# Expert phase: row gathers issued one block further ahead, with a longer slot table and an extra gather before the first block

A Trainium2 kernel in raw Bass, reviewed for correctness before it was run.

## The reference

~~~python
import numpy as np
import jax
import jax.numpy as jnp
def _softmax(x, axis=-1):
    return jax.nn.softmax(x, axis=axis)
def _gelu(x):
    return jax.nn.gelu(x, approximate=True)
def _silu(x):
    return jax.nn.silu(x)
def _sigmoid(x):
    return jax.nn.sigmoid(x)
def _layernorm(x, axis=-1, eps=1e-05):
    m = jnp.mean(x, axis=axis, keepdims=True)
    v = jnp.var(x, axis=axis, keepdims=True)
    return (x - m) / jnp.sqrt(v + eps)
def _scatter_add(tgt, idx, src, axis=0):
    return tgt.at[idx].add(src)
def _segment_sum(src, seg, n):
    return jax.ops.segment_sum(src, seg, n)
kernel_name = 'mk_seq_postln_d1_jaxref_r4_32d902'
def setup_inputs(seed: int=0):
    np.random.seed(seed)
    _w = jnp.asarray
    def _L0_attn_setup():
        import jax, jax.numpy as jnp
        import numpy as np
        B, N, D_IN, D_OUT, HEADS = (4, 1024, 256, 256, 16)
        D_HEAD = D_OUT // HEADS
        key = jax.random.key(seed)
        ks = jax.random.split(key, 5)
        x = jax.random.normal(ks[0], (B, N, D_IN), dtype=jnp.float32)
        s_in = 1.0 / np.sqrt(D_IN)
        s_out = 1.0 / np.sqrt(D_OUT)
        Wq = jax.random.normal(ks[1], (D_IN, D_OUT), dtype=jnp.float32) * s_in
        Wk = jax.random.normal(ks[2], (D_IN, D_OUT), dtype=jnp.float32) * s_in
        Wv = jax.random.normal(ks[3], (D_IN, D_OUT), dtype=jnp.float32) * s_in
        Wo = jax.random.normal(ks[4], (D_OUT, D_OUT), dtype=jnp.float32) * s_out
        bo = jnp.zeros((D_OUT,), dtype=jnp.float32)
        return {'x': x, 'Wq': Wq, 'Wk': Wk, 'Wv': Wv, 'Wo': Wo, 'bo': bo}
    _L0_attn_in = _L0_attn_setup()
    def _L0_ffn_setup():
        import jax, jax.numpy as jnp
        import numpy as np
        TOP_K = 2
        CAP_FACTOR = 1.25
        def _gelu(x):
            return 0.5 * x * (1.0 + jnp.tanh(jnp.sqrt(2.0 / jnp.pi) * (x + 0.044715 * x ** 3)))
        key = jax.random.key(seed)
        ks = jax.random.split(key, 6)
        B, S, D, F, E = (4, 512, 256, 1024, 8)
        return {'hidden_states': jax.random.normal(ks[0], (B, S, D), dtype=jnp.float32), 'wr': jax.random.normal(ks[1], (E, D), dtype=jnp.float32) * 0.02, 'w1': jax.random.normal(ks[2], (E, D, F), dtype=jnp.float32) * 0.02, 'b1': jnp.zeros((E, F), dtype=jnp.float32), 'w2': jax.random.normal(ks[3], (E, F, D), dtype=jnp.float32) * 0.02, 'b2': jnp.zeros((E, D), dtype=jnp.float32)}
    _L0_ffn_in = _L0_ffn_setup()
    _d = {'L0_attn_x': _L0_attn_in['x'], 'L0_attn_Wq': _L0_attn_in['Wq'], 'L0_attn_Wk': _L0_attn_in['Wk'], 'L0_attn_Wv': _L0_attn_in['Wv'], 'L0_attn_Wo': _L0_attn_in['Wo'], 'L0_attn_bo': _L0_attn_in['bo'], 'L0_ffn_wr': _L0_ffn_in['wr'], 'L0_ffn_w1': _L0_ffn_in['w1'], 'L0_ffn_b1': _L0_ffn_in['b1'], 'L0_ffn_w2': _L0_ffn_in['w2'], 'L0_ffn_b2': _L0_ffn_in['b2']}
    _x0 = _d['L0_attn_x']
    _d['L0_attn_x'] = jax.random.normal(jax.random.fold_in(jax.random.key(seed), 1), (16, 1024, 256), dtype=_x0.dtype)
    del _x0
    return _d
def reference(L0_attn_x, L0_attn_Wq, L0_attn_Wk, L0_attn_Wv, L0_attn_Wo, L0_attn_bo, L0_ffn_wr, L0_ffn_w1, L0_ffn_b1, L0_ffn_w2, L0_ffn_b2):
    def _L0_attn_ref(x, Wq, Wk, Wv, Wo, bo):
        import jax, jax.numpy as jnp
        import numpy as np
        B, N, D_IN, D_OUT, HEADS = (4, 1024, 256, 256, 16)
        D_HEAD = D_OUT // HEADS
        q = jax.nn.softmax(jnp.einsum('bni,io->bno', x, Wq), axis=-1)
        k = jax.nn.softmax(jnp.einsum('bni,io->bno', x, Wk), axis=-2)
        v = jnp.einsum('bni,io->bno', x, Wv)
        scale = 1.0 / np.sqrt(D_HEAD).astype(np.float32)
        ctx = jnp.einsum('bnd,bne->bde', k, v) * scale
        y = jnp.einsum('bnd,bde->bne', q, ctx) / jnp.float32(D_OUT)
        return jnp.einsum('bnd,de->bne', y, Wo) + bo
    def _L0_ffn_ref(hidden_states, wr, w1, b1, w2, b2):
        import jax, jax.numpy as jnp
        import numpy as np
        TOP_K = 2
        CAP_FACTOR = 1.25
        def _gelu(x):
            return 0.5 * x * (1.0 + jnp.tanh(jnp.sqrt(2.0 / jnp.pi) * (x + 0.044715 * x ** 3)))
        B, S, D = hidden_states.shape
        E = wr.shape[0]
        x = hidden_states.reshape(-1, D)
        T = x.shape[0]
        logits = x @ wr.T
        vals, idx = jax.lax.top_k(logits, TOP_K)
        sparse = jnp.full((T, E), -jnp.inf, dtype=logits.dtype)
        sparse = sparse.at[jnp.arange(T)[:, None], idx].set(vals)
        gating = jax.nn.softmax(sparse, axis=-1)
        cap = max(8, int(max(1, T * TOP_K // E) * CAP_FACTOR))
        mask = (idx[:, :, None] == jnp.arange(E)).any(axis=1)
        pos = jnp.cumsum(mask.astype(jnp.int32), axis=0) - 1
        keep = mask & (pos < cap)
        slot = jnp.where(keep, pos, cap)
        e_grid = jnp.broadcast_to(jnp.arange(E)[None, :], (T, E))
        t_grid = jnp.broadcast_to(jnp.arange(T)[:, None], (T, E))
        dispatch = jnp.full((E, cap + 1), T, dtype=jnp.int32)
        dispatch = dispatch.at[e_grid, slot].set(t_grid)[:, :cap]
        x_pad = jnp.concatenate([x, jnp.zeros((1, D), x.dtype)], axis=0)
        g_pad = jnp.concatenate([gating, jnp.zeros((1, E), gating.dtype)], axis=0)
        xg = x_pad[dispatch]
        h = _gelu(jnp.einsum('ecd,edf->ecf', xg, w1) + b1[:, None, :])
        y = jnp.einsum('ecf,efd->ecd', h, w2) + b2[:, None, :]
        g = g_pad[dispatch, jnp.arange(E)[:, None]]
        wy = y * g[..., None]
        out = jax.ops.segment_sum(wy.reshape(-1, D), dispatch.reshape(-1), num_segments=T + 1)[:T]
        return out.reshape(B, S, D)
    x = L0_attn_x
    x = _layernorm(x + _L0_attn_ref(x, L0_attn_Wq, L0_attn_Wk, L0_attn_Wv, L0_attn_Wo, L0_attn_bo), axis=-1)
    x = _layernorm(x + _L0_ffn_ref(x, L0_ffn_wr, L0_ffn_w1, L0_ffn_b1, L0_ffn_w2, L0_ffn_b2), axis=-1)
    return x
_drawn_inputs = setup_inputs
def setup_inputs(seed=0):
    import zlib
    import numpy as np
    out = dict(_drawn_inputs(seed))
    spreads = {'L0_attn_bo': (0.0, 0.1), 'L0_ffn_b1': (0.0, 0.306), 'L0_ffn_b2': (0.0, 0.1)}
    factors = {'L0_attn_Wq': 8.0, 'L0_attn_Wk': 8.0, 'L0_attn_Wv': 8.0, 'L0_attn_Wo': 8.0}
    for name, (base, spread) in spreads.items():
        noise = np.random.default_rng([zlib.crc32(name.encode()), seed]).standard_normal(out[name].shape)
        drawn = base * np.exp(spread * noise) if base else spread * noise
        out[name] = jnp.asarray(drawn.astype(out[name].dtype))
    for name, factor in factors.items():
        out[name] = (out[name] * factor).astype(out[name].dtype)
    return out
~~~

## The kernel before

This version passed the check below.

Parts that the change does not touch are left out, as marked.

~~~python
import numpy as np
import concourse.bass as bass
from concourse import mybir
from contextlib import ExitStack
def build(nc, x, x_t, wq, wk, wv_t, wo, wo_t, bo, bo_t, wr_t, w1, b1_t, w2, b2, out):
    F = mybir.dt.float32
    R = mybir.dt.float32r
    I = mybir.dt.int32
    ALU = mybir.AluOpType
    ACT = mybir.ActivationFunctionType
    X = mybir.AxisListType.X
    NB, N, D = x.shape
    E, _, FF = w1.shape
    P = 128
    T = NB * N
    TILES = N // P
    PAIRS = TILES // 2
    DK = D // P
    FT = FF // P
    CAP = max(8, int(T * 2 // E * 1.25))
    BLK = 256
    UNITS = 4
    BT = BLK // P
    MINI = 4
    CLOSED = NB - 3
    TCOLS = MINI * BT + E * CAP // P + 2 * BT
    SLOTS = TCOLS * P
    EC = CAP // P
    BLOCKS = CAP // BLK
    HEADS = 16
    CTX_SCALE = 1.0 / float(np.sqrt(D // HEADS)) / D
    EPS = 1e-5
    DROPPED = float(2 ** 23)
    assert FT == 2 * UNITS and CAP % BLK == 0 and NB % 2 == 0 and E % 2 == 0 and TILES == 8 and DK == 2 and FT == 8
    x_rows = x.rearrange("b (p t) d -> b p (t d)", t=TILES)
    xt_rows = x_t.rearrange("b (k p) n -> b p k n", p=P)
    x1_dram = nc.dram_tensor("x1_rows", (T + BLK, D), F, kind="Internal").ap()
    EW = 4
    table_dram = nc.dram_tensor("slot_table", (SLOTS, EW), I, kind="Internal").ap()
    stage_dram = nc.dram_tensor("stage", ((E * BLOCKS + 2) * BLK, D), F, kind="Internal").ap()
    x1_store = x1_dram[0:T, :].rearrange("(b p t) d -> b p (t d)", p=P, t=TILES)
    out_dram = out.rearrange("b n d -> (b n) d")
    out_store = out.rearrange("b (p t) d -> b p (t d)", t=TILES)
    table_rows = table_dram.rearrange("(p c) w -> p (c w)", p=P)
    outer = ExitStack()
    with outer:
        def sem(name):
            return outer.enter_context(nc.semaphore(name))
        def sems(name, n):
            return [sem(f"{name}{i}") for i in range(n)]
        apart = sem("apart")
        def wait_apart(eng, which, value):
            eng.wait_ge(which, value)
            eng.sem_inc(apart, 1)
        def keep(name, shape, dt=F):
            return outer.enter_context(nc.sbuf_tensor(name, shape, dt))
        ident = keep("ident", [P, P])
        keep("ahead", [P, 16])
        w_raw = keep("w_raw", [P, 2 * DK * FF])
        w_hi = [keep("w_hi0", [P, 2 * DK * FF], R), None]
        w_lo = [keep("w_lo0", [P, 2 * DK * FF], R), None]
        keep("behind", [P, 16])
        b1_sb = keep("b1_sb", [P, E * FT])
        plan = keep("plan", [P, 32], I)
        mini_table = keep("mini_table", [P, MINI * BT, EW], I)
        table_in = keep("table_in", [P, E * EC + 2 * BT, EW], I)
        rows = keep("rows", [P, BT, D])
        rows_second = keep("rows_second", [P, BT, D])
        y_raw = keep("y_raw", [P, BT, D])
        base = keep("base", [P, BT, D])
        mini_last = keep("mini_last", [P, BT, D])
        W1 = DK * FF
        w_loaded = sem("w_loaded")
        w_split = sem("w_split")
        bias_loaded = sem("bias_loaded")
        gathered, first_gathered = sem("gathered"), sem("first_gathered")
        attention_left = sem("attention_left")
        ENGINES = 5
        program = outer.enter_context(nc.Block())
        def interleaved(row, k):
            return row.rearrange("p (i k) -> p k i", k=DK)[:, k, :]
        def load_expert(sp, e):
            sp.dma_start(w_raw[:, 0:W1].rearrange("p (k f) -> p k f", k=DK),
                         w1[e, :, :].rearrange("(p k) f -> p k f", p=P)).then_inc(w_loaded, 16)
            sp.dma_start(w_raw[:, W1:2 * W1].rearrange("p (k d) -> p k d", k=FT),
                         w2[e, :, :].rearrange("(k p) d -> p k d", p=P)).then_inc(w_loaded, 16)
        with ExitStack() as phase:
            def sb(name, shape, dt=F):
                return phase.enter_context(nc.sbuf_tensor(name, shape, dt))
            def ps(name, shape):
                return phase.enter_context(nc.psum_tensor(name, shape, F))
            DX = D + E
# ... lines 93 to 125 left out
            score = sb("score", [P, TILES, E])
            pick = sb("pick", [P, 2, TILES, E])
            top = sb("top", [P, 2, TILES])
            best = sb("best", [P, TILES])
# ... lines 130 to 141 left out
            where = [sb(f"where{i}", [P, 2, TILES], I) for i in range(2)]
            entry = [sb(f"entry{i}", [P, 2, TILES, EW], I) for i in range(2)]
            leads = sb("leads", [P, 2, TILES], I)
            blocks_f = sb("blocks_f", [P, 2 * E + 1])
            counts = sb("counts", [P, E])
            pad_entries = sb("pad_entries", [P, TCOLS, EW], I)
            zero_rows = sb("zero_rows", [P, D])
            mini_rows = sb("mini_rows", [P, MINI * BT, D])
            mini_b2 = sb("mini_b2", [P, D])
            mini_hi, mini_lo = sb("mini_hi", [P, DK, BLK], R), sb("mini_lo", [P, DK, BLK], R)
            mini_part = sb("mini_part", [P, MINI * BT])
            mini_stats, mini_mv = sb("mini_stats", [P, BT, 6]), sb("mini_mv", [P, BT, 2])
            mini_rstd, mini_mean = sb("mini_rstd", [P, BT]), sb("mini_mean", [P, BT])
# ... lines 155 to 162 left out
            mini_flat = xt_raw[:, :].rearrange("p (n t d) -> p n t d", t=BT, d=D)
            mini_y = [mini_flat[:, n, :, :] for n in range(MINI - 2)] + [mini_last]
            flat = lambda w: w[:, :, :].rearrange("p k d -> p (k d)")[:, 0:2 * BLK]
            mini_h_hi = [flat(w) for w in (wk_hi, wq_hi, wvo_hi, g_hi)]
# ... lines 167 to 227 left out
            def _(sp):
# ... lines 229 to 257 left out
                for t in range(BT):
                    sp.dma_start(x1_dram[T + t * P:T + (t + 1) * P, :], zero_rows[:, :]).then_inc(pads_stored, 16)
                load_expert(sp, 0)
                sp.dma_start(b1_sb[:, :], b1_t).then_inc(bias_loaded, 16)
# ... lines 262 to 273 left out
                def body(pair, u, x_left=True, xt_left=True, second=False, mini=False):
# ... lines 275 to 284 left out
                    if mini:
# ... lines 286 to 288 left out
                        sp.dma_start(mini_table[:, :, :].rearrange("p c w -> p (c w)"),
                                     table_rows[:, 0:MINI * BT * EW]).then_inc(mini_table_loaded, 16)
                    if xt_left:
                        sp.wait_ge(xt_lo_done, b + 3)
# ... lines 293 to 308 left out
                for u in range(2):
                    sp.wait_ge(entries_written[u], 16 * 2 * TILES * (NB // 2))
                sp.dma_start(table_in[:, :, :].rearrange("p c w -> p (c w)"),
                             table_rows[:, MINI * BT * EW:]).then_inc(rest_loaded, 16)
                for half in range(2):
                    store_alone(NB - 1, half)
# ... lines 315 to 322 left out
            def _(pool):
# ... lines 324 to 335 left out
                made(nc.gpsimd.iota(ints[:, 0, :], pattern=[[-1, E]], base=E, channel_multiplier=0))
                made(nc.gpsimd.iota(ints[:, 1, :], pattern=[[CAP, E]], base=MINI * BLK, channel_multiplier=0))
                for u in range(2):
                    for c in range(2):
# ... lines 340 to 344 left out
                made(nc.gpsimd.memset(mini_rows[:, :, :], 0.0))
                made(nc.gpsimd.tensor_scalar(slot_end[:, :], slot_next[:, :], float(CAP), None, ALU.add))
                nc.gpsimd.memset(minus_half[:, :], -0.5).then_inc(consts_made, 1)
                nc.gpsimd.memset(zero_rows[:, :], 0.0).then_inc(pads_made, 1)
                made(nc.gpsimd.memset(pad_entries[:, :, :], 0))
                for w in range(2):
                    made(nc.gpsimd.iota(pad_entries[:, :, w].rearrange("p (a t) -> p a t", t=BT), pattern=[[0, TCOLS // BT], [P, BT]], base=T, channel_multiplier=1))
                nc.gpsimd.memset(leads[:, :, :], 0).then_inc(pads_made, 1)
                def norm_chain(b):
# ... lines 354 to 373 left out
                EARLY = 3
                AHEAD = 2
# ... lines 376 to 378 left out
                def mini_put(n):
                    wait_apart(pool, mini_y_done, n + 1)
                    for t in range(BT):
                        pool.indirect_dma_start(
                            out=out_dram, out_offset=bass.IndirectOffsetOnAxis(ap=mini_table[:, n * BT + t, 0:1], axis=0),
                            in_=mini_y[n][:, t, :], in_offset=None,
                            bounds_check=T - 1, oob_is_err=False).then_inc(mini_put_done, 16)
                def scatter(b, u, tiles):
                    for t in tiles:
                        for c in range(2):
                            pool.indirect_dma_start(
                                out=table_dram, out_offset=bass.IndirectOffsetOnAxis(ap=where[u][:, c, t:t + 1], axis=0),
                                in_=entry[u][:, c, t, :], in_offset=None,
                                bounds_check=SLOTS - 1, oob_is_err=False).then_inc(entries_written[u], 16)
                pool.wait_ge(pads_stored, 16 * (1 + BT))
                def body(pair, u, first, last):
# ... lines 395 to 417 left out
                    if isinstance(b, int) and b == CLOSED + 1:
                        wait_apart(pool, mini_table_loaded, 16)
                        for c in range(MINI * BT):
                            pool.indirect_dma_start(
                                out=mini_rows[:, c, :], out_offset=None, in_=x1_dram[0:CLOSED * N, :],
                                in_offset=bass.IndirectOffsetOnAxis(ap=mini_table[:, c, 0:1], axis=0),
                                bounds_check=CLOSED * N - 1, oob_is_err=False).then_inc(mini_gathered, 16)
                        return
# ... lines 426 to 442 left out
                wait_apart(pool, rest_loaded, 16)
                for block, dst, landed in ((0, rows, first_gathered), (1, rows_second, gathered)):
                    for t in range(BT):
                        pool.indirect_dma_start(
                            out=dst[:, t, :], out_offset=None, in_=x1_dram,
                            in_offset=bass.IndirectOffsetOnAxis(ap=table_in[:, block * BT + t, 0:1], axis=0)).then_inc(landed, 16)
                pool.wait_ge(mini_put_done, 16 * BT * (MINI - 2))
                pool.sem_inc(attention_left, 1)
            @program.scalar
            def _(act):
# ... lines 453 to 592 left out
                for g in range(UNITS):
                    mini_unit(3, g)
                act.wait_ge(mini_gathered, 16 * MINI * BT)
                nc.scalar.activation(base[:, :, :], mini_rows[:, (MINI - 1) * BT:, :], ACT.Copy).then_inc(mini_base_done, 1)
                act.wait_ge(mini_base_done, 1)
                act.sem_inc(attention_left, 1)
            @program.vector
            def _(dve):
                V = nc.vector
# ... lines 602 to 652 left out
                ROUTE_STEPS = 25
                def router(b, u, state):
# ... lines 655 to 684 left out
                    def address(pair, scattered):
# ... lines 686 to 701 left out
                        for c in range(2):
                            V.scalar_tensor_tensor(entry[u][:, c, :, 3].bitcast(F), slot_f[:, 1 - c, :], DROPPED, leads[:, c, :],
                                                   ALU.is_ge, ALU.is_ge)
                        V.scalar_tensor_tensor(where[u][:, :, :], slot_p[:, :, :], float(TCOLS), slot_c[:, :, :], ALU.mult, ALU.add)
                    def gates():
                        gate = entry[u][:, :, :, 2].bitcast(F)
# ... lines 708 to 726 left out
                def body(pair, u, first, last):
                    b = pair * 2 + u
                    prev = pair if u == 1 else pair - 1
                    more = not last
                    split_next = not (isinstance(pair, int) and pair == NB // 2 - 1)
# ... lines 732 to 807 left out
                def close_slots():
                    V.tensor_scalar(closed[:, 0:1], slot_next[:, 0:1], float(MINI * BLK), None, ALU.max).then_inc(closed_step, 1)
                    dve.wait_ge(closed_step, 1)
                    V.tensor_tensor(closed[:, 1:2], closed[:, 0:1], slot_next[:, 0:1], ALU.subtract).then_inc(closed_step, 1)
# ... lines 812 to 893 left out
                def plan_sums():
# ... lines 895 to 897 left out
                    plan_next(V.tensor_copy(plan[:, 0:2 * E + 1], blocks_f[:, :]))
                for n in range(1, MINI):
                    mini_add_up(n - 1)
                    mini_unit(n, 0)
                    mini_unit(n, 1)
                    mini_unit(n, 2)
                    mini_unit(n, 3)
                    if n < MINI - 1:
                        mini_split_lo(n + 1)
                    mini_finish(n - 1)
# ... lines 908 to 910 left out
                    elif n == 2:
                        plan_blocks(13, 17)
                    else:
                        plan_blocks(17, BLOCKS)
                        plan_sums()
                    mini_sum(n)
                dve.wait_ge(mini_y_raw_done, MINI)
                dve.wait_ge(w_split, 2)
                dve.sem_inc(attention_left, 1)
            @program.tensor
            def _(pe):
# ... lines 922 to 969 left out
                def body(pair, u, first, last):
# ... lines 971 to 985 left out
                    def context(j):
                        if j == 0:
                            pe.wait_ge(x_loaded[u], 64 * (pair + 1))
                            if first:
                                pe.wait_ge(wvo_split, 2)
                            else:
                                pe.wait_ge(r_done, TILES * b)
                        pe.wait_ge(kt_done, PAIRS * b + j + 1)
# ... lines 994 to 1000 left out
                    def transpose_q(j):
                        if j == 0:
                            pe.wait_ge(q_exp_done, TILES * (b + 1))
                        if j >= 2:
                            pe.wait_ge(qt_lo_done, PAIRS * b + j - 1)
                        else:
                            pe.wait_ge(kt_done, PAIRS * b + j + 3)
                        for i in range(2):
# ... lines 1009 to 1068 left out
                def mini_rows_turned(n):
                    if n == 0:
                        pe.wait_ge(mini_gathered, 16 * MINI * BT)
                        pe.wait_ge(qt_lo_done, PAIRS * NB - 1)
                    else:
                        pe.wait_ge(mini_lo_done, n)
                    for k in range(DK):
# ... lines 1076 to 1095 left out
                def mini_down(n, g):
                    pe.wait_ge(mini_h_lo_done, n * UNITS + g + 1)
                    if g == 0:
                        if n == 0:
                            pe.wait_ge(qt_lo_done, PAIRS * NB)
                        else:
                            pe.wait_ge(mini_y_raw_done, n)
                    for f in (2 * g, 2 * g + 1):
# ... lines 1104 to 1133 left out
                batches(pe, body)
                for n in range(MINI):
                    for g in range(UNITS):
                        mini_up(n, g)
                    if n == 0:
                        rank(NB - 1)
                    mini_down(n, 0)
                    if n < MINI - 1:
                        mini_rows_turned(n + 1)
                    for g in range(1, UNITS):
                        mini_down(n, g)
                pe.wait_ge(mini_h_used, MINI * UNITS)
                pe.sem_inc(attention_left, 1)
        with ExitStack() as phase:
            def sb(name, shape, dt=F):
                return phase.enter_context(nc.sbuf_tensor(name, shape, dt))
            def ps(name, shape):
                return phase.enter_context(nc.psum_tensor(name, shape, F))
            w_hi[1] = sb("w_hi1", [P, 2 * DK * FF], R)
            w_lo[1] = sb("w_lo1", [P, 2 * DK * FF], R)
            TCOLS = E * EC
            table = sb("table", [P, BT + TCOLS + 2 * BT, EW], I)
            pick_idx, base_idx, put_idx = (sb(f"{n}_idx", [P, BT], I) for n in ("pick", "base", "put"))
            gate = sb("gate", [P, BT, 2])
            part = sb("part", [P, BT])
            stats = sb("stats_b", [P, BT, 6])
            mean_var = sb("mean_var_b", [P, BT, 2])
            rstd, mean, minus_half = sb("rstd_b", [P, BT]), sb("mean_b", [P, BT]), sb("minus_half_b", [P, BT])
            sb("spare", [P, 32])
            xt_hi, xt_lo = sb("bt_hi", [P, DK, BLK], R), sb("bt_lo", [P, DK, BLK], R)
            h_hi = sb("h_hi", [P, UNITS, 2 * BLK], R)
            h_lo = sb("h_lo", [P, UNITS, 2 * BLK], R)
            b2_sb = sb("b2_sb", [P, E * D])
            y = sb("y", [P, BT, D])
            x4 = sb("x4", [P, BLK // 32, D // 4])
            h_ps = ps("h_ps", [P, UNITS, 2 * BLK])
            y_ps = ps("y_ps", [P, BT, D])
            t_ps = ps("tb_ps", [P, 2 * BLK])
            table_padded = sem("table_padded")
            idx_ready = sem("idx_ready")
            put_done, put_ready = sem("put_done"), sem("put_ready")
            stored, first_stored = sem("stored"), sem("first_stored")
            x4_loaded, first_turned = sem("x4_loaded"), sem("first_turned")
            base_done, base_loaded = sem("base_done"), sem("base_loaded")
            var_done, root_done = sem("var_done"), sem("root_done")
            sum_step, pick_ready, base_ready, gate_ready = sem("sum_step"), sem("pick_ready"), sem("base_ready"), sem("gate_ready")
            xt_ready, bt_hi_done, bt_lo_done = sem("xt_ready"), sem("bt_hi_done"), sem("bt_lo_done")
            h_ready, gelu_done, h_hi_done, h_lo_done, h_used = (
                sem("h_ready"), sem("gelu_done"), sem("h_hi_done"), sem("h_lo_done"), sem("h_used"))
            y_raw_done, y_done, b2_loaded = sem("y_raw_done"), sem("y_done"), sem("b2_loaded")
            STEPS = 6
            def blocks_of(eng, e):
                return (eng.value_load(plan[0:1, bass.ds(e, 1)], min_val=5, max_val=BLOCKS),
                        eng.value_load(plan[0:1, bass.ds(e + E, 1)], min_val=0, max_val=(E - 1) * BLOCKS))
            def all_blocks(eng):
                return eng.value_load(plan[0:1, 2 * E:2 * E + 1], min_val=5 * E, max_val=E * BLOCKS)
# ... lines 1190 to 1196 left out
            def column(n, w):
                return table[:, bass.ds(n * BT, BT), w]
            @program.sync
            def _(sp):
                def block_of(n):
                    return stage_dram[bass.ds(n * BLK, BLK), :]
                def store_rows(n, src, done):
                    sp.dma_start(block_of(n).rearrange("(t p) d -> p t d", p=P), src[:, :, :]).then_inc(done, 16)
# ... lines 1205 to 1213 left out
                sp.wait_ge(first_gathered, 16 * BT)
                store_rows(0, rows, first_stored)
                sp.wait_ge(gathered, 16 * BT)
                store_rows(1, rows_second, stored)
                load_x4(1)
                sp.wait_ge(first_stored, 16)
                total = all_blocks(sp)
                with sp.Fori(0, total) as n:
                    load_base(n)
                    sp.wait_ge(gathered, 16 * BT * (n + 2))
                    store_rows(n + 2, rows, stored)
                    wait_apart(sp, xt_ready, n + 1)
                    load_x4(n + 2)
                sp.wait_ge(x4_loaded, 64 * (total + 1))
                wait_apart(sp, put_done, 16 * BT * (total + 1) + 16)
            @program.gpsimd
            def _(pool):
                G = nc.gpsimd
                pool.wait_ge(attention_left, ENGINES)
                G.tensor_copy(table[:, 0:BT, :], mini_table[:, (MINI - 1) * BT:, :]).then_inc(table_padded, 1)
                G.tensor_copy(table[:, BT:BT + EC, :], table_in[:, 0:EC, :]).then_inc(table_padded, 1)
                G.memset(minus_half[:, :], -0.5).then_inc(table_padded, 1)
                pool.wait_ge(table_padded, 3)
                def gather(n):
                    pool.wait_ge(stored, 16 * (n - 1))
                    wait_apart(pool, pick_ready, n - 1)
                    for t in range(BT):
                        pool.indirect_dma_start(
                            out=rows[:, t, :], out_offset=None, in_=x1_dram,
                            in_offset=bass.IndirectOffsetOnAxis(ap=pick_idx[:, t:t + 1], axis=0)).then_inc(gathered, 16)
                def root(n):
                    pool.wait_ge(var_done, n + 1)
                    G.tensor_tensor(rstd[:, :], rstd[:, :], minus_half[:, :], ALU.pow).then_inc(root_done, 1)
                def take_up_sums(n):
                    pool.wait_ge(base_done, 16 * (n + 1))
                    wait_apart(pool, base_ready, n + 1)
                    for t in range(BT):
                        pool.indirect_dma_start(
                            out=base[:, t, :], out_offset=None, in_=out_dram,
                            in_offset=bass.IndirectOffsetOnAxis(ap=base_idx[:, t:t + 1], axis=0),
                            bounds_check=T - 1, oob_is_err=False).then_inc(base_loaded, 16)
                def put(n, unit=None):
                    wait_apart(pool, y_done, n + 1)
                    if unit is not None:
                        wait_apart(pool, h_used, n * UNITS + unit)
                    for t in range(BT):
                        pool.indirect_dma_start(
                            out=out_dram, out_offset=bass.IndirectOffsetOnAxis(ap=put_idx[:, t:t + 1], axis=0),
                            in_=y[:, t, :], in_offset=None,
                            bounds_check=T - 1, oob_is_err=False).then_inc(put_done, 16)
                G.iota(put_idx[:, :], pattern=[[P, BT]], base=T, channel_multiplier=1).then_inc(table_padded, 1)
                pool.wait_ge(y_raw_done, 1)
                wait_apart(pool, table_padded, 4)
                pool.indirect_dma_start(
                    out=out_dram, out_offset=bass.IndirectOffsetOnAxis(ap=put_idx[:, 0:1], axis=0),
                    in_=y[:, 0, :], in_offset=None,
                    bounds_check=T - 1, oob_is_err=False).then_inc(put_done, 16)
                for t in range(BT):
                    pool.indirect_dma_start(
                        out=out_dram, out_offset=bass.IndirectOffsetOnAxis(ap=mini_table[:, (MINI - 2) * BT + t, 0:1], axis=0),
                        in_=mini_last[:, t, :], in_offset=None,
                        bounds_check=T - 1, oob_is_err=False).then_inc(mini_put_done, 16)
                def lay_table(e):
                    before = pool.value_load(plan[0:1, E + e:E + e + 1], min_val=5 * e, max_val=e * BLOCKS)
                    cols = EC + 2 * BT if e == E - 1 else EC
                    G.tensor_copy(table[:, bass.ds(before * BT + BT, cols), :],
                                  table_in[:, e * EC:e * EC + cols, :]).then_inc(table_padded, 1)
                    pool.wait_ge(table_padded, 4 + e)
                pool.wait_ge(first_stored, 16)
                def first_body(n, lays=()):
                    root(n)
                    put(n)
                    gather(n + 2)
                    for e in lays:
                        lay_table(e)
                    pool.wait_ge(put_done, 16 * BT * (n + 1) + 16)
                    take_up_sums(n)
                def body(n, lays=(None, None)):
                    root(n)
                    take_up_sums(n)
                    if lays[0] is not None:
                        lay_table(lays[0])
                    put(n, 1)
                    gather(n + 2)
                    if lays[1] is not None:
                        lay_table(lays[1])
                def expert(e):
                    blocks, before = blocks_of(pool, e)
                    first_body(before)
                    with pool.Fori(1, blocks) as block:
                        body(before + block)
                first_body(0, (1, 2))
                body(1, (3, 4))
                body(2, (5, 6))
                body(3, (7, None))
                blocks, _ = blocks_of(pool, 0)
                pool.wait_ge(mini_put_done, 16 * BT * (MINI - 1))
                with pool.Fori(4, blocks) as block:
                    body(block)
                expert(1)
                with pool.Fori(1, E // 2) as half:
                    for eu in range(2):
                        expert(half * 2 + eu)
                total = all_blocks(pool)
                root(total)
                put(total)
                pool.wait_ge(gathered, 16 * BT * (total + 1))
            @program.scalar
            def _(act):
                def split_hi():
                    nc.scalar.activation(xt_hi[:, :, :].rearrange("p k n -> p (k n)"), t_ps[:, :], ACT.Copy).then_inc(bt_hi_done, 1)
                act.wait_ge(attention_left, ENGINES)
                act.wait_ge(first_turned, 1)
                split_hi()
                act.dma_start(b2_sb[:, :], b2.rearrange("(a e) d -> a (e d)", a=1).broadcast_to([P, E * D])).then_inc(b2_loaded, 16)
                load_expert(act, 1)
                def body(n, e, eu, load=False):
                    for g in range(UNITS):
                        wait_apart(act, h_ready, n * UNITS + g + 1)
                        for i in range(2):
                            half = h_ps[:, g, i * BLK:(i + 1) * BLK]
                            nc.scalar.activation(half, half, ACT.Gelu_apprx_tanh,
                                                 bias=b1_sb[:, bass.ds(e * FT + 2 * g + i, 1)]).then_inc(gelu_done, 1)
                        act.wait_ge(gelu_done, n * FT + 2 * g + 2)
                        nc.scalar.activation(h_hi[:, g, :], h_ps[:, g, :], ACT.Copy).then_inc(h_hi_done, 1)
# ... lines 1339 to 1347 left out
                    body(before + 4, e, eu, load)
                    with act.Fori(5, blocks) as block:
                        body(before + block, e, eu)
                with act.Fori(0, E // 2 - 1) as half:
                    for eu in range(2):
                        expert(half * 2 + eu, eu, True)
                for eu in range(2):
                    expert(E - 2 + eu, eu, False)
            @program.vector
            def _(dve):
                V = nc.vector
                dve.wait_ge(attention_left, ENGINES)
                V.memset(y[:, :, :], 0.0).then_inc(y_raw_done, 1)
                def split_lo(n):
                    dve.wait_ge(bt_hi_done, n + 1)
                    V.tensor_tensor(xt_lo[:, :, :].rearrange("p k n -> p (k n)"), t_ps[:, :],
                                    xt_hi[:, :, :].rearrange("p k n -> p (k n)").bitcast(F), ALU.subtract).then_inc(bt_lo_done, 1)
                def pick(n):
                    dve.wait_ge(gathered, 16 * BT * (n - 1))
                    V.tensor_copy(pick_idx[:, :], column(n + 1, 0)).then_inc(pick_ready, 1)
                def turn_rows(n):
                    dve.wait_ge(x4_loaded, 64 * n)
                    V.transpose(t_ps[:, :].rearrange("p (b g i) -> p b g i", b=DK, i=32),
                                x4[:, :, :].rearrange("p g (i b) -> p b g i", b=DK)).then_inc(xt_ready, 1)
                def gates(n):
                    V.tensor_copy(gate[:, :, :], table[:, bass.ds(n * BT, BT), 2:4].bitcast(F)).then_inc(gate_ready, 1)
                    dve.wait_ge(gate_ready, n + 1)
                    V.tensor_scalar(part[:, :], gate[:, :, 1], -1.0, 1.0, ALU.mult, ALU.add).then_inc(put_ready, 1)
                def add_up(n):
                    dve.wait_ge(y_raw_done, n + 1)
                    dve.wait_ge(put_ready, n + 1)
                    if not (isinstance(n, int) and n == 0):
                        dve.wait_ge(base_loaded, 16 * BT * n)
                    for t in range(BT):
                        ins = V.scalar_tensor_tensor(y_raw[:, t, :], y_raw[:, t, :], gate[:, t, 0:1], base[:, t, :],
                                                     ALU.mult, ALU.add)
                    ins.then_inc(sum_step, 1)
# ... lines 1385 to 1410 left out
                split_lo(0)
                dve.wait_ge(table_padded, 4)
                gates(0)
                CH = 2 * DK * FF // 8
                def split_piece(e, eu, piece):
                    cols = slice(piece * CH, (piece + 1) * CH)
                    dve.wait_ge(w_loaded, 32 * (e + 2))
                    V.tensor_copy(w_hi[1 - eu][:, cols], w_raw[:, cols]).then_inc(w_split, 1)
                    dve.wait_ge(w_split, 3 + e * 16 + piece * 2)
                    V.tensor_tensor(w_lo[1 - eu][:, cols], w_raw[:, cols], w_hi[1 - eu][:, cols].bitcast(F),
                                    ALU.subtract).then_inc(w_split, 1)
                def body(n, e, eu, turn=None, split=False):
                    late = turn == 1
                    if split and late:
                        split_piece(e, eu, 2)
                    if not late:
                        add_up(n)
                        base_of(n)
                        spread(n)
                    for g in range(UNITS):
                        dve.wait_ge(h_hi_done, n * UNITS + g + 1)
                        V.tensor_tensor(h_lo[:, g, :], h_ps[:, g, :], h_hi[:, g, :].bitcast(F), ALU.subtract).then_inc(h_lo_done, 1)
                        if late and g == 1:
                            add_up(n)
                            base_of(n)
                            spread(n)
                        if g == UNITS - 2:
                            turn_rows(n + 1)
                        if g == (2 if late else 0):
                            factors(n)
                            finish_rows(n)
                        if g == UNITS - 1:
                            if split and not late:
                                split_piece(e, eu, 2 * turn)
                            split_lo(n + 1)
                            if e == 0 and turn == 3:
                                dve.wait_ge(table_padded, 4 + E - 1)
                            pick(n + 2)
                            gates(n + 1)
                            if split:
                                split_piece(e, eu, 2 * turn + 1)
                    dve.wait_ge(y_done, n + 1)
                    if e == 0 and turn == 0:
                        dve.wait_ge(b2_loaded, 16)
                    wait_apart(dve, h_used, (n + 1) * UNITS)
                    V.tensor_tensor(y_raw[:, :, :], y_ps[:, :, :],
                                    b2_sb[:, bass.ds(e * D, D)].rearrange("p (a d) -> p a d", a=1).broadcast_to([P, BT, D]),
                                    ALU.add).then_inc(y_raw_done, 1)
                def expert(half, eu, last):
                    e = half * 2 + eu
                    blocks, before = blocks_of(dve, e)
                    for turn in range(4):
                        body(before + turn, e, eu, turn, not last)
                    with dve.Fori(4, blocks) as block:
                        body(before + block, e, eu)
                for e in range(E):
                    expert(e // 2, e % 2, e == E - 1)
                total = all_blocks(dve)
                add_up(total)
                spread(total)
                factors(total)
                finish_rows(total)
            @program.tensor
            def _(pe):
                pe.wait_ge(attention_left, ENGINES)
                pe.wait_ge(first_gathered, 16 * BT)
                for k in range(DK):
                    for t in range(BT):
                        c = k * BLK + t * P
                        ins = nc.tensor.transpose(t_ps[:, c:c + P], interleaved(rows[:, t, :], k), ident[:, :])
                ins.then_inc(first_turned, 1)
                def between(half, eu):
                    wait_apart(pe, w_split, 2 + 16 * (half * 2 + eu))
# ... lines 1484 to 1521 left out
def kernel(L0_attn_x, L0_attn_Wq, L0_attn_Wk, L0_attn_Wv, L0_attn_Wo, L0_attn_bo,
# ... lines 1523 to 1526 left out
    NB, N, D = x.shape
    P, TILES = 128, N // 128
    E, FF = L0_ffn_b1.shape
# ... lines 1530 to 1541 left out
    args = [nc.dram_tensor(f"in_{n}", a.shape, mybir.dt.from_np(a.dtype), kind="ExternalInput").ap() for n, a in arrays.items()]
    out = nc.dram_tensor("out", (NB, N, D), mybir.dt.float32, kind="ExternalOutput").ap()
# ... lines 1544 to 1547 left out
~~~

## The change

The change moves the indirect gather of token rows one block earlier in the expert pipeline, so that rows are in SBUF well before the Sync engine stages them to DRAM. Block 2 is now gathered in a prologue straight from `table_in`, and each trip `n` then gathers block `n + 3` from indices that the Vector engine picks in the same trip. The slot table and its padding grow by one block to cover the longer look-ahead. The waits on `pick_ready`, `table_padded` and the final `gathered` count shift to match.

~~~diff
--- before.py
+++ after.py
@@ -22,9 +22,9 @@
     UNITS = 4
     BT = BLK // P
     MINI = 4
     CLOSED = NB - 3
-    TCOLS = MINI * BT + E * CAP // P + 2 * BT
+    TCOLS = MINI * BT + E * CAP // P + 3 * BT
     SLOTS = TCOLS * P
     EC = CAP // P
     BLOCKS = CAP // BLK
     HEADS = 16
@@ -62,9 +62,10 @@
         keep("behind", [P, 16])
         b1_sb = keep("b1_sb", [P, E * FT])
         plan = keep("plan", [P, 32], I)
         mini_table = keep("mini_table", [P, MINI * BT, EW], I)
-        table_in = keep("table_in", [P, E * EC + 2 * BT, EW], I)
+        table_in = keep("table_in", [P, E * EC + 3 * BT, EW], I)
+        keep("aside", [P, 24])
         rows = keep("rows", [P, BT, D])
         rows_second = keep("rows_second", [P, BT, D])
         y_raw = keep("y_raw", [P, BT, D])
         base = keep("base", [P, BT, D])
@@ -1151,16 +1152,16 @@
                 return phase.enter_context(nc.psum_tensor(name, shape, F))
             w_hi[1] = sb("w_hi1", [P, 2 * DK * FF], R)
             w_lo[1] = sb("w_lo1", [P, 2 * DK * FF], R)
             TCOLS = E * EC
-            table = sb("table", [P, BT + TCOLS + 2 * BT, EW], I)
+            table = sb("table", [P, BT + TCOLS + 3 * BT, EW], I)
             pick_idx, base_idx, put_idx = (sb(f"{n}_idx", [P, BT], I) for n in ("pick", "base", "put"))
             gate = sb("gate", [P, BT, 2])
             part = sb("part", [P, BT])
             stats = sb("stats_b", [P, BT, 6])
             mean_var = sb("mean_var_b", [P, BT, 2])
             rstd, mean, minus_half = sb("rstd_b", [P, BT]), sb("mean_b", [P, BT]), sb("minus_half_b", [P, BT])
-            sb("spare", [P, 32])
+            sb("spare", [P, 24])
             xt_hi, xt_lo = sb("bt_hi", [P, DK, BLK], R), sb("bt_lo", [P, DK, BLK], R)
             h_hi = sb("h_hi", [P, UNITS, 2 * BLK], R)
             h_lo = sb("h_lo", [P, UNITS, 2 * BLK], R)
             b2_sb = sb("b2_sb", [P, E * D])
@@ -1235,9 +1236,9 @@
                 G.memset(minus_half[:, :], -0.5).then_inc(table_padded, 1)
                 pool.wait_ge(table_padded, 3)
                 def gather(n):
                     pool.wait_ge(stored, 16 * (n - 1))
-                    wait_apart(pool, pick_ready, n - 1)
+                    wait_apart(pool, pick_ready, n - 2)
                     for t in range(BT):
                         pool.indirect_dma_start(
                             out=rows[:, t, :], out_offset=None, in_=x1_dram,
                             in_offset=bass.IndirectOffsetOnAxis(ap=pick_idx[:, t:t + 1], axis=0)).then_inc(gathered, 16)
@@ -1274,17 +1275,22 @@
                         in_=mini_last[:, t, :], in_offset=None,
                         bounds_check=T - 1, oob_is_err=False).then_inc(mini_put_done, 16)
                 def lay_table(e):
                     before = pool.value_load(plan[0:1, E + e:E + e + 1], min_val=5 * e, max_val=e * BLOCKS)
-                    cols = EC + 2 * BT if e == E - 1 else EC
+                    cols = EC + 3 * BT if e == E - 1 else EC
                     G.tensor_copy(table[:, bass.ds(before * BT + BT, cols), :],
                                   table_in[:, e * EC:e * EC + cols, :]).then_inc(table_padded, 1)
                     pool.wait_ge(table_padded, 4 + e)
                 pool.wait_ge(first_stored, 16)
+                wait_apart(pool, first_turned, 1)
+                for t in range(BT):
+                    pool.indirect_dma_start(
+                        out=rows[:, t, :], out_offset=None, in_=x1_dram,
+                        in_offset=bass.IndirectOffsetOnAxis(ap=table_in[:, 2 * BT + t, 0:1], axis=0)).then_inc(gathered, 16)
                 def first_body(n, lays=()):
                     root(n)
                     put(n)
-                    gather(n + 2)
+                    gather(n + 3)
                     for e in lays:
                         lay_table(e)
                     pool.wait_ge(put_done, 16 * BT * (n + 1) + 16)
                     take_up_sums(n)
@@ -1293,9 +1299,9 @@
                     take_up_sums(n)
                     if lays[0] is not None:
                         lay_table(lays[0])
                     put(n, 1)
-                    gather(n + 2)
+                    gather(n + 3)
                     if lays[1] is not None:
                         lay_table(lays[1])
                 def expert(e):
                     blocks, before = blocks_of(pool, e)
@@ -1316,9 +1322,9 @@
                         expert(half * 2 + eu)
                 total = all_blocks(pool)
                 root(total)
                 put(total)
-                pool.wait_ge(gathered, 16 * BT * (total + 1))
+                pool.wait_ge(gathered, 16 * BT * (total + 2))
             @program.scalar
             def _(act):
                 def split_hi():
                     nc.scalar.activation(xt_hi[:, :, :].rearrange("p k n -> p (k n)"), t_ps[:, :], ACT.Copy).then_inc(bt_hi_done, 1)
@@ -1362,9 +1368,9 @@
                     dve.wait_ge(bt_hi_done, n + 1)
                     V.tensor_tensor(xt_lo[:, :, :].rearrange("p k n -> p (k n)"), t_ps[:, :],
                                     xt_hi[:, :, :].rearrange("p k n -> p (k n)").bitcast(F), ALU.subtract).then_inc(bt_lo_done, 1)
                 def pick(n):
-                    dve.wait_ge(gathered, 16 * BT * (n - 1))
+                    wait_apart(dve, gathered, 16 * BT * (n - 1))
                     V.tensor_copy(pick_idx[:, :], column(n + 1, 0)).then_inc(pick_ready, 1)
                 def turn_rows(n):
                     dve.wait_ge(x4_loaded, 64 * n)
                     V.transpose(t_ps[:, :].rearrange("p (b g i) -> p b g i", b=DK, i=32),
@@ -1442,11 +1448,11 @@
                         if g == UNITS - 1:
                             if split and not late:
                                 split_piece(e, eu, 2 * turn)
                             split_lo(n + 1)
-                            if e == 0 and turn == 3:
-                                dve.wait_ge(table_padded, 4 + E - 1)
-                            pick(n + 2)
+                            if e == 0 and turn in (2, 3):
+                                dve.wait_ge(table_padded, 4 + (1 if turn == 2 else E - 1))
+                            pick(n + 3)
                             gates(n + 1)
                             if split:
                                 split_piece(e, eu, 2 * turn + 1)
                     dve.wait_ge(y_done, n + 1)
~~~

## The check

The check is the build for the chip, then a run in the instruction-level simulator with its race detector on. The run must end, and the outputs must be finite and agree with the reference within bounds. The ways it can end:

A. it passes
B. a data race: two accesses to the same memory (SBUF, PSUM or DRAM) that nothing orders, a PSUM bank conflict among them
C. a semaphore race: a wait that different increments can meet, or an increment or clear that is not ordered with a wait and can change what the wait sees
D. deadlock or hang: instructions wait on each other for ever, whether the build finds the cycle, the simulator stops, or the run times out
E. NaN or inf turns up in an output or on the way
F. wrong values: finite, but they differ from the reference by more than the check allows
G. a read of memory that was never written or still holds another tile's data, or an access out of bounds
H. the build refuses the kernel: no space, an operand or instruction that the hardware rules do not allow, or a check of the builder such as low-precision accumulation
I. the chip stops the program with an error

## The review, before the run

Numbers: T = 16384, CAP = 5120, BT = 2, EC = 40, BLOCKS = 20. One block's gather adds 32 to `gathered`, and one store adds 16 to `stored`.

**Table sizes.**
- The outer TCOLS becomes 8 + 320 + 6 = 334, which is even, so the pad iota still divides by BT.
- `table_in` has 326 columns, equal to 334 − 8. `lay_table(7)` reads columns 280..326.
- `table` has 328 columns. The largest pick is `column(total + 3)`; at total = 160 that is columns 326..328. `lay_table(7)` has written them with pad entries, which point at the zeroed rows from T on.
- `aside` (96 B) and the smaller `spare` make the shift of the tiles after them, in the outer and expert groups, a whole 128 B step. Safe.

**Table order.** Trip `n` now reads table block `n + 4`. Expert 0 has at least 5 blocks, so block 6 may belong to expert 1. It is first read on turn 2, behind `table_padded >= 5`, which is `lay_table(1)`. Turn 3 waits for 11, all the tables. Trips 0 and 1 read blocks 4 and 5, which no later lay touches. Safe.

**`pick_idx`.** `pick(n + 3)` waits `gathered >= 32(n + 2)`, so the preceding gather has finished with the indices. The first pick is `pick(3)`, and `gather(3)` waits `pick_ready >= 1`. Safe.

**`rows` in the loop.** `gather(n + 3)` waits `stored >= 16(n + 2)`, which Sync produces in its own trip `n`. In the lines shown, neither that store nor the pick depends on this gather, so there is no cycle. Turn 3's wait for `lay_table(7)` is met in `body(3, (7, None))`, before that trip's put and gather. The last gather is `total + 2`, matching the new final wait.

**`rows` in the prologue.** Block 0 is read by `store_rows(0, rows, first_stored)` and by the TensorE transposes. Pool waits `first_stored` and `first_turned` before overwriting it. Safe.

**`gathered` in the prologue: least trusted.** At the end of attention, Pool issues block 0 on `first_gathered` and block 1 (`rows_second`) on `gathered`. Sync then runs `sp.wait_ge(gathered, 16 * BT)` and `store_rows(1, rows_second, stored)`, so 32 must mean that both block 1 DMAs have landed.

Previously the next increments came from `gather(2)`, behind `pool.wait_ge(stored, 16)`. That store follows Sync's wait, so the two sets of increments could not mix.

The new prologue gather adds two DMAs to the same `gathered` behind only `first_stored >= 16` and `first_turned >= 1`. Both descend from `first_gathered`, which is block 0. Sync issues the store of block 0 before it waits on `gathered`, so its completion says nothing about block 1.

The other Pool waits shown in between are `attention_left`, `table_padded`, `y_raw_done` and `mini_put_done`. None of them carries block 1's completion either.

Four DMAs worth 64 can therefore be in flight while Sync waits for 32. One from block 1 and one from block 2, or partial counts from all four, meet the wait while part of `rows_second` is still being written.

Issue order on the Pool queue does not help. The Trainium skill's DMA page says completion is not FIFO, and that two in-flight DMAs sharing a semaphore can fill each other's count. The kernel already gives blocks 0 and 1 separate semaphores, although they leave the same queue back to back.

The consequent hazard is an unordered read of `rows_second` by the store. The ambiguous wait is the cause and the likelier first report. A `pool.wait_ge(gathered, 16 * BT)` or `pool.wait_ge(stored, 16)` before the prologue gather would address the completion mix. The `stored` wait also places Sync's wait before the new increments.

**Later `gathered` waits.** Sync's wait for `32(n + 2)` precedes the store that releases `gather(n + 3)`, and the pick's wait precedes `pick_ready`. Both are unambiguous.

**Numerics.** The arithmetic is unchanged.

Chances: A 0.15, B 0.12, C 0.64, D 0.03, E 0.01, F 0.02, G 0.01, H 0.02, I 0.00.

Forecast: C

## The result

The version failed with a semaphore race.

~~~text
SemaphoreRace: Pool (I-5552) increments semaphore 104:gathered from 32 to 48 and is not ordered after SP (I-5446)'s wait for it >= 32, which can be met by Pool (I-1192) (incremented it to 16), Pool (I-1195) (incremented it to 32) and also by Pool (I-1195) (incremented it to 32) and this update: on hardware the wait may pass after either.
~~~

## The repair

A later version passed the same check. Against the failing version:

~~~diff
--- before.py
+++ after.py
@@ -1275,18 +1275,19 @@
                         in_=mini_last[:, t, :], in_offset=None,
                         bounds_check=T - 1, oob_is_err=False).then_inc(mini_put_done, 16)
                 def lay_table(e):
                     before = pool.value_load(plan[0:1, E + e:E + e + 1], min_val=5 * e, max_val=e * BLOCKS)
                     cols = EC + 3 * BT if e == E - 1 else EC
                     G.tensor_copy(table[:, bass.ds(before * BT + BT, cols), :],
                                   table_in[:, e * EC:e * EC + cols, :]).then_inc(table_padded, 1)
                     pool.wait_ge(table_padded, 4 + e)
                 pool.wait_ge(first_stored, 16)
+                wait_apart(pool, stored, 16)
                 wait_apart(pool, first_turned, 1)
                 for t in range(BT):
                     pool.indirect_dma_start(
                         out=rows[:, t, :], out_offset=None, in_=x1_dram,
                         in_offset=bass.IndirectOffsetOnAxis(ap=table_in[:, 2 * BT + t, 0:1], axis=0)).then_inc(gathered, 16)
                 def first_body(n, lays=()):
                     root(n)
                     put(n)
                     gather(n + 3)
~~~

## Why

The fault is that the new prologue gather adds to `gathered` before Sync's first wait on that semaphore is known to have passed.

**Counting the increments.** At the end of attention, the Pool loop entry `(1, rows_second, gathered)` issues two DMAs for block 1. Each adds 16, taking `gathered` from 0 to 16 and from 16 to 32. By that count they are I-1192 and I-1195.

Sync's `sp.wait_ge(gathered, 16 * BT)`, a wait for 32, stands before `store_rows(1, rows_second, stored)`. It is I-5446. The next increments shown come from the new prologue loop, which gathers block 2 into `rows` with `.then_inc(gathered, 16)`. Its first DMA takes the count from 32 to 48, so it is I-5552.

**What orders the two.** Before the prologue loop, Pool waits with `pool.wait_ge(first_stored, 16)` and `wait_apart(pool, first_turned, 1)`.
- Sync issues the block 0 store, which raises `first_stored`, before it waits on `gathered`.
- TensorE raises `first_turned` after `pe.wait_ge(first_gathered, 16 * BT)`.

Both come from block 0. Neither says that block 1 has landed or that Sync has passed its wait. The wait for 32 can then be met by I-1192 and I-1195, as intended, or by I-1195 and I-5552 while I-1192 is still incomplete. The message lists these two cases.

**Why the earlier version passed.** Block 2 was then gathered by `gather(n + 2)` at n = 0, where `pool.wait_ge(stored, 16 * (n - 1))` with argument 2 asks for 16. That store follows Sync's wait. Moving block 2 out of `gather` kept the `first_stored` wait and added the `first_turned` wait, which protect `rows`, but left behind the `stored` wait, which kept the `gathered` counts apart. `rows_second` needs no protection from a write to `rows`, so the dropped wait was not needed to guard the overwritten buffer.

**The repair.** The single added line is `wait_apart(pool, stored, 16)`. The other lines of that diff are context.
- The first 16 on `stored` can come only from the block 1 store. The next store, in Sync's loop, waits for `gathered` at 64, which needs the prologue gather itself.
- Sync issues the block 1 store after its wait for 32. Once Pool sees `stored` at 16, that wait has passed and both block 1 DMAs have landed. The prologue increments come strictly later.
- No cycle results in the lines shown, because the block 1 store depends only on `attention_left`, which Pool has already waited for, and on gathers that Pool issued at the end of attention.

This is a cure. It adds a real dependency on the consumer and restores the order that the old `gather(2)` had. The passing run also shows that the remaining look-ahead changes need no further repair under this check.

**What is not settled.** A wait by Pool for `gathered` to reach 32 would ensure that block 1 had landed. It would not place the new increments after Sync's wait, so whether the checker would accept it is not run. Whether the simulated store ever read stale rows in the failing version is not shown.

## On a chip

A chip could be harmed too: the Trainium skill's page "DMA: Bandwidth & Descriptors" reports, measured on trn2, that two in-flight DMAs sharing one semaphore can fill each other's count and leave partitions stale. Here Sync could store part of `rows_second` to `stage_dram` before block 1 had landed, and wrong token rows would follow without an error. Pool does much other work between the two gathers, so how often this would happen is not shown; no chip run is shown.

## The review in hindsight

The forecast of C was right, and so was the place. The deciding step was to ask what the prologue's two waits descend from: "Both descend from `first_gathered`, which is block 0." Comparing this with the old `gather(2)`, which waited for `stored` at 16, showed what the move had lost.

The review's pairing of "One from block 1 and one from block 2" is the second case in the tool's message. Its remark that the `stored` wait "also places Sync's wait before the new increments" describes the repair that passed.

The review set out two possible repairs almost side by side. It could have said more plainly that a Pool wait on `gathered` leaves the new increments unordered with Sync's wait, which is the relation the message names. No other flaw stands out.

## What to carry to other kernels

When a DMA is hoisted to an earlier place, list every wait it leaves behind and ask what each one ordered. A wait may guard the semaphore's count as well as the buffer being overwritten.
Where DMAs share a counting semaphore, ordering the next producer after the consumer's wait on the previous count keeps the counts apart; being ordered merely after a wait on some other buffer need not. Issue order on one queue does not supply that order for DMAs, since they may complete out of order.
A wait on something the consumer does after its own wait, such as the store here, gives that order if nothing else can meet that wait.
